# A change to a kernel

A Trainium2 kernel in Tile for eight cores. Each change is traced through the code before it is run; then its result is given, and at the end why.

## The inputs

From the reference program:

~~~python
kernel_name = 'mk_xattn_ffn_d1_seqx_r2_4c7ecb'
~~~

The reference program's inputs, by name, type and shape, before any split over the cores:

~~~text
x: bfloat16 [16, 512, 512]
ctx_1024: bfloat16 [16, 77, 512]
L0_xattn_w_sim: bfloat16 [1536]
L0_xattn_b_sim: bfloat16 [1]
L0_xattn_W_qv: bfloat16 [2048, 512]
L0_xattn_b_qv: bfloat16 [512]
L0_ffn_W1: bfloat16 [512, 2048]
L0_ffn_b1: bfloat16 [2048]
L0_ffn_quantum_phases: bfloat16 [2048]
L0_ffn_quantum_weights_real: bfloat16 [2048]
L0_ffn_quantum_weights_imag: bfloat16 [2048]
L0_ffn_W2: bfloat16 [2048, 512]
L0_ffn_b2: bfloat16 [512]
~~~

## The kernel

This version passes the check below.

~~~python
import math
import concourse.tile as tile
from concourse import bass, mybir
from concourse.libnrt import (
    PhysicalAddress,
    get_dma_mask_from_physical,
    logical_to_physical_core_id,
)
from concourse.masks import make_identity
BF = mybir.dt.bfloat16
F32 = mybir.dt.float32
I32 = mybir.dt.int32
I16 = mybir.dt.int16
ALU = mybir.AluOpType
ACTF = mybir.ActivationFunctionType
AX = mybir.AxisListType
NB = 2
S = 512
D = 512
J = 77
F = 2048
T = 4
K = 4
M = 16
EPS = 1e-5
TURN = 65536.0
UNIT = TURN / (2.0 * math.pi)
RAD = (2.0 * math.pi / TURN) * (1.0 - 3e-7)
def input_shard_spec():
    c = ("core_a", "core_b", "hbm")
    return {"x": (c, None, None), "ctx_1024": (c, None, None)}
def kernel(tc, ins, outs):
    nc = tc.nc
    x, ctx = ins["x"], ins["ctx_1024"]
    out = outs[0]
    w_sim, b_qv = ins["L0_xattn_w_sim"], ins["L0_xattn_b_qv"]
    W_qv, W1, W2 = ins["L0_xattn_W_qv"], ins["L0_ffn_W1"], ins["L0_ffn_W2"]
    b1, b2 = ins["L0_ffn_b1"], ins["L0_ffn_b2"]
    th, wr, wi = (
        ins["L0_ffn_quantum_phases"],
        ins["L0_ffn_quantum_weights_real"],
        ins["L0_ffn_quantum_weights_imag"],
    )
    from contextlib import ExitStack
    es = ExitStack()
    const = es.enter_context(tc.tile_pool(name="const", bufs=1))
    wk = es.enter_context(tc.tile_pool(name="wk", bufs=2))
    ff = es.enter_context(tc.tile_pool(name="ff", bufs=3))
    ps_h = es.enter_context(tc.tile_pool(name="ps_h", bufs=4, space=bass.MemoryType.PSUM))
    ps_a = es.enter_context(tc.tile_pool(name="ps_a", bufs=3, space=bass.MemoryType.PSUM))
    ps_t = es.enter_context(tc.tile_pool(name="ps_t", bufs=1, space=bass.MemoryType.PSUM))
    groups = [(i, 0, D) for i in range(6)]
    groups += [(i, c, c + D // 2) for i in (6, 7) for c in (0, D // 2)]
    landD = [nc.dram_tensor(f"land{i}", [8, 128, D], BF) for i in range(T)]
    landS = const.tile([128, T, 7, D], BF, name="landS")
    def landing(i, rank, c0, c1):
        if i < T:
            return landD[i][rank, :, c0:c1]
        return landS[:, i - T, rank - 1, c0:c1]
    with es, tc.collective(
        replica_groups=[list(range(8))], shared_outs=[a[:] for a in landD] + [landS[:]], sems=len(groups)
    ) as cc:
        xs = [const.tile([128, T, D], BF, name=f"xs{b}") for b in range(NB)]
        hq = [const.tile([J, D], BF, name=f"hq{b}") for b in range(NB)]
        wq = const.tile([128, 4, K, D], BF, name="wq")
        w1 = const.tile([128, K, F], BF, name="w1")
        w2 = const.tile([128, M, D], BF, name="w2")
        prm = const.tile([64, 128], BF, name="prm")
        wsr = const.tile([12, 128], BF, name="wsr")
        b2t = const.tile([128, D], BF, name="b2t")
        hqWs = [const.tile([J + 1, D], BF, name=f"hqW{b}") for b in range(NB)]
        ATs = [const.tile([J + 1, S], BF, name=f"AT{b}") for b in range(NB)]
        xv = [x[b].rearrange("(t p) d -> p t d", p=128) for b in range(NB)]
        for t in range(T):
            nc.sync.dma_start(out=xs[0][:, t, :], in_=xv[0][:, t, :])
            if t == 1:
                nc.sync.dma_start(out=hq[0][:], in_=ctx[0])
                nc.sync.dma_start(
                    out=wsr[:], in_=w_sim.rearrange("(m p) -> m p", p=128)
                )
        wqv = W_qv.rearrange("(g k p) n -> p g k n", g=4, p=128)
        nc.sync.dma_start(out=wq[:, 1], in_=wqv[:, 1])
        nc.sync.dma_start(out=hq[1][:], in_=ctx[1])
        for b in range(NB):
            nc.sync.dma_start(out=hqWs[b][J : J + 1, :], in_=b_qv[:].unsqueeze(0))
        nc.sync.dma_start(out=wq[:, 2], in_=wqv[:, 2])
        nc.sync.dma_start(out=xs[1][:], in_=xv[1])
        for g in (3, 0):
            nc.sync.dma_start(out=wq[:, g], in_=wqv[:, g])
        for i, v in enumerate((th, wr, wi, b1)):
            nc.sync.dma_start(
                out=prm[16 * i : 16 * i + 16, :],
                in_=v.rearrange("(m p) -> m p", p=128),
            )
        nc.sync.dma_start(out=b2t[:], in_=b2[:].partition_broadcast(128))
        w1v = W1.rearrange("(k p) f -> p k f", p=128)
        for q in range(4):
            nc.sync.dma_start(
                out=w1[:, :, q * 512 : (q + 1) * 512],
                in_=w1v[:, :, q * 512 : (q + 1) * 512],
            )
        w2v = W2.rearrange("(m p) n -> p m n", p=128)
        for q in range(4):
            nc.sync.dma_start(
                out=w2[:, q * 4 : (q + 1) * 4, :], in_=w2v[:, q * 4 : (q + 1) * 4, :]
            )
        ident = const.tile([128, 128], BF, name="ident")
        make_identity(nc, ident[:])
        ones = const.tile([128, 512], BF, name="ones")
        nc.vector.memset(ones[:], 1.0)
        epsT = const.tile([128, 1], F32, name="epsT")
        nc.vector.memset(epsT[:], EPS)
        nc.scalar.preload_act_table_set("natural_log_exp_and_others")
        mhalf = const.tile([128, T], F32, name="mhalf")
        nc.vector.memset(mhalf[:], -0.5)
        for b in range(NB):
            nc.gpsimd.memset(ATs[b][:], 1.0)
        def warm(n):
            wp = ps_h.tile([128, S], F32, name="wp", tag="h")
            for i in range(n):
                nc.tensor.matmul(
                    wp[:], lhsT=ones[:, 0:128], rhs=ones[:], start=True, stop=True
                )
        warm(6)
        wcol = const.tile([128, 12], F32, name="wcol")
        w2c = const.tile([128, K], BF, name="w2c")
        def sim_params():
            pw = ps_a.tile([128, 12], BF, name="pw", tag="acc")
            nc.tensor.transpose(pw[:], wsr[:], ident[:12, :12])
            nc.scalar.copy(wcol[:], pw[:])
            nc.scalar.copy(w2c[:], pw[:, 4:8])
        prmT = const.tile([128, 64], F32, name="prmT")
        phb = const.tile([128, M], F32, name="phb")
        gg = const.tile([128, M], F32, name="gg")
        b1T = prmT[:, 48:64]
        sc = const.tile([128, 2 * M], F32, name="sc")
        phs = const.tile([128, 2 * M], I32, name="phs")
        def ffn_params():
            pp = ps_t.tile([128, 64], BF, name="pp", tag="tp")
            nc.tensor.transpose(pp[:], prm[:], ident[:64, :64])
            nc.scalar.copy(prmT[:], pp[:])
            thT = prmT[:, 0:M]
            ph = phs[:].rearrange("p (a m) -> p a m", a=2)
            nc.gpsimd.tensor_scalar(
                ph[:, 0], thT, UNIT, 0.0, op0=ALU.mult, op1=ALU.add
            )
            nc.gpsimd.tensor_scalar(
                ph[:, 1], thT, UNIT, TURN / 4, op0=ALU.mult, op1=ALU.add
            )
            ph16 = phs[:].bitcast(I16)[:, 0 : 4 * M : 2]
            phf = const.tile([128, M], F32, name="phf")
            nc.gpsimd.tensor_copy(phf[:], ph16[:, 0:M])
            nc.gpsimd.tensor_scalar_mul(phb[:], b1T, 0.1 * UNIT)
            nc.gpsimd.tensor_add(phb[:], phb[:], phf[:])
        def ffn_gain():
            wrT, wiT = prmT[:, M : 2 * M], prmT[:, 2 * M : 3 * M]
            ph16 = phs[:].bitcast(I16)[:, 0 : 4 * M : 2]
            nc.scalar.activation(sc[:], ph16, ACTF.Sin, scale=RAD)
            g2 = const.tile([128, M], F32, name="g2")
            nc.gpsimd.tensor_mul(gg[:], sc[:, M : 2 * M], wrT)
            nc.gpsimd.tensor_mul(g2[:], sc[:, 0:M], wiT)
            nc.gpsimd.tensor_add(gg[:], gg[:], g2[:])
            nc.gpsimd.tensor_mul(gg[:], gg[:], wiT)
            nc.gpsimd.tensor_scalar_mul(gg[:], gg[:], 0.1)
        def rstd(mv, rs, a, b):
            ve = wk.tile([128, T], F32, name="ve")
            nc.gpsimd.tensor_scalar_add(ve[:, a:b], mv[:, a:b, 1], EPS)
            nc.gpsimd.tensor_tensor(
                rs[:, a:b], ve[:, a:b], mhalf[:, a:b], op=ALU.pow
            )
        def bstat(src):
            st_ = wk.tile([128, 6], F32, name="st_", bufs=4)
            nc.vector.bn_stats(st_[:], src)
            return st_
        def stats(mv, ts, src):
            sts = [bstat(src(t)) for t in ts]
            for t, st_ in zip(ts, sts):
                nc.vector.bn_aggr(mv[:, t, :], st_[:])
        def evac(eng, dst, src):
            if eng is nc.scalar:
                nc.scalar.copy(dst, src)
            else:
                eng.tensor_copy(dst, src)
        def transpose_in(src, dst, t, eng, alt=False):
            pool, tag = {False: (ps_t, "tp"), True: (ps_h, "h"), "a": (ps_a, "acc")}[alt]
            tp = pool.tile([128, K, 128], BF, name="tp", tag=tag)
            for k in range(K):
                nc.tensor.transpose(
                    tp[:, k, :], src[:, k * 128 : (k + 1) * 128], ident[:]
                )
            evac(eng, dst[:, :, t * 128 : (t + 1) * 128], tp[:])
        st = [dict() for _ in range(NB)]
        for b in range(NB):
            q = st[b]
            for n, shape, dt in (
                ("mv", [128, T, 2], F32),
                ("rs", [128, T], F32),
                ("hqT", [128, K, J], BF),
                ("G", [128, K, J], BF),
                ("srow", [1, T, J], BF),
                ("nmx", [128, T], F32),
                ("ex", [128, T, J], BF),
                ("rsum", [128, T], F32),
                ("An", [128, T, J], BF),
                ("e", [128, T], BF),
                ("ngm", [128, 1], F32),
                ("hcs", [128, K], F32),
                ("x1", [128, T, D], F32),
                ("mv2", [128, T, 2], F32),
                ("rs2", [128, T], F32),
            ):
                q[n] = const.tile(shape, dt, name=f"{n}{b}")
            scr = const.tile([128, M, S], BF, name=f"scr{b}")
            q["scr"] = scr
            q["xn"] = scr[:, 0:4, :]
            q["xnT"] = scr[:, 4:8, :]
            q["Wp"] = scr[:, 8:12, :]
            q["z"] = q["xn2T"] = scr[:, 12:16, :]
        def tok_stats(b, ts):
            stats(st[b]["mv"], ts, lambda t: xs[b][:, t, :])
        def tok_ln(b, a, e):
            lv = wk.tile([128, T], F32, name="lvt", bufs=4)
            nc.scalar.activation(
                lv[:, a:e], st[b]["mv"][:, a:e, 1], ACTF.Ln, bias=epsT[:]
            )
            st[b]["lv"] = lv
        def tok_exp(b, a, e):
            nc.scalar.activation(
                st[b]["rs"][:, a:e], st[b]["lv"][:, a:e], ACTF.Exp, scale=-0.5
            )
        def tok_rstd(b, a, e):
            tok_ln(b, a, e)
            tok_exp(b, a, e)
        asum = const.tile([128, 1], F32, name="asum")
        amean = const.tile([128, 1], F32, name="amean")
        assq = const.tile([128, 1], F32, name="assq")
        alv = const.tile([128, 1], F32, name="alv")
        def a_sum(b, t):
            junk = wk.tile([128, D], BF, name="junk")
            nc.scalar.activation(
                junk[:], xs[b][:, t, :], ACTF.Identity, accum_out=asum[:]
            )
        def a_mean():
            nc.scalar.mul(amean[:], asum[:], -1.0 / D)
        def a_ssq(b, t):
            junk = wk.tile([128, D], BF, name="junk")
            nc.scalar.activation(
                junk[:], xs[b][:, t, :], ACTF.Square, bias=amean[:], accum_out=assq[:]
            )
        def a_rstd(b, t):
            nc.scalar.activation(alv[:], assq[:], ACTF.Ln, scale=1.0 / D, bias=epsT[:])
            nc.scalar.activation(
                st[b]["rs"][:, t : t + 1], alv[:], ACTF.Exp, scale=-0.5
            )
        def a_apply(b, t):
            nc.vector.tensor_scalar(
                st[b]["xn"][:, t, :],
                xs[b][:, t, :],
                amean[:],
                st[b]["rs"][:, t : t + 1],
                op0=ALU.add,
                op1=ALU.mult,
            )
        def tok_apply(b, t):
            mv, rs, xn = (st[b][n] for n in ("mv", "rs", "xn"))
            nc.vector.tensor_scalar(
                xn[:, t, :],
                xs[b][:, t, :],
                mv[:, t, 0:1],
                rs[:, t : t + 1],
                op0=ALU.subtract,
                op1=ALU.mult,
            )
        def tok_T(b, t, eng, alt=False):
            transpose_in(st[b]["xn"][:, t, :], st[b]["xnT"], t, eng, alt)
        def ctx_side(b):
            ctx_hp(b)
            ctx_ev(b)
        def ctx_hp(b):
            pool, tag = (ps_h, "h") if b else (ps_t, "tp")
            hp = pool.tile([128, K, J + 1], BF, name="hp", tag=tag)
            for k in range(K):
                nc.tensor.transpose(
                    hp[:, k, 0:J], hq[b][:, k * 128 : (k + 1) * 128], ident[:J, :J]
                )
            st[b]["hp"] = hp
        def ctx_ev(b):
            hqT, G = st[b]["hqT"], st[b]["G"]
            nc.scalar.copy(hqT[:], st[b]["hp"][:, :, 0:J])
            for k in range(K):
                nc.gpsimd.tensor_scalar(
                    G[:, k, :],
                    hqT[:, k, :],
                    wcol[:, 8 + k : 9 + k],
                    wcol[:, k : k + 1],
                    op0=ALU.mult,
                    op1=ALU.add,
                )
        def ctx_row(b):
            ctx_rowmm(b)
            ctx_rowev(b)
        def ctx_rowmm(b):
            hqT = st[b]["hqT"]
            sp = ps_h.tile([1, J], F32, name="sp", tag="h")
            for k in range(K):
                nc.tensor.matmul(
                    sp[:],
                    lhsT=w2c[:, k : k + 1],
                    rhs=hqT[:, k, :],
                    start=(k == 0),
                    stop=(k == K - 1),
                )
            st[b]["sp"] = sp
        def ctx_rowev(b):
            nc.scalar.copy(
                st[b]["srow"][:], st[b]["sp"][:].unsqueeze(1).to_broadcast([1, T, J])
            )
        def ctx_w2(b, a=0, e=K, ev=True):
            if a == 0:
                st[b]["hw"] = ps_h.tile([J, D], F32, name="hw", tag="h")
            hw = st[b]["hw"]
            for k in range(a, e):
                nc.tensor.matmul(
                    hw[:],
                    lhsT=st[b]["hqT"][:, k, :],
                    rhs=wq[:, 1, k, :],
                    start=(k == 0),
                    stop=(k == K - 1),
                )
            if e == K and ev:
                ctx_w2ev(b)
        def ctx_w2ev(b):
            nc.scalar.copy(hqWs[b][0:J, :], st[b]["hw"][:])
        def simil(b, h):
            G, srow, xnT = (st[b][n] for n in ("G", "srow", "xnT"))
            sim = ps_h.tile([128, 2, 128], F32, name="sim", tag="h")
            nc.tensor.matmul(
                sim[:, :, 0:J], lhsT=ones[0:1, 0:128], rhs=srow[:, 0:2, :],
                start=True, stop=False,
            )
            for i in range(2):
                t = 2 * h + i
                for k in range(K):
                    nc.tensor.matmul(
                        sim[:, i, 0:J],
                        lhsT=xnT[:, k, t * 128 : (t + 1) * 128],
                        rhs=G[:, k, :],
                        start=False,
                        stop=(i == 1 and k == K - 1),
                    )
            st[b][f"sim{h}"] = sim
        def smax(b, h):
            smax_max(b, h)
            smax_exp(b, h)
        def smax_max(b, h):
            sim, nmx = st[b][f"sim{h}"], st[b]["nmx"]
            nc.vector.tensor_reduce(
                nmx[:, 2 * h : 2 * h + 2],
                sim[:, :, 0:J],
                axis=AX.X,
                op=ALU.max,
                negate=True,
            )
        def smax_exp(b, h):
            sim, nmx, ex, rsum = (st[b][n] for n in (f"sim{h}", "nmx", "ex", "rsum"))
            for i in range(2):
                t = 2 * h + i
                nc.scalar.activation(
                    ex[:, t, :],
                    sim[:, i, 0:J],
                    ACTF.Exp,
                    bias=nmx[:, t : t + 1],
                    accum_out=rsum[:, t : t + 1],
                )
        def gmax(b):
            m1 = wk.tile([128, 1], BF, name="m1")
            nc.vector.tensor_reduce(m1[:], st[b]["nmx"][:], axis=AX.X, op=ALU.min)
            st[b]["m1"] = m1
        def gmaxT(b):
            m1 = st[b]["m1"]
            pool, tag = (ps_h, "h") if b else (ps_t, "tp")
            mp = pool.tile([1, 128], BF, name="mp", tag=tag)
            nc.tensor.transpose(mp[:], m1[:], ident[:])
            st[b]["mp"] = mp
        def gmax2(b):
            mg = wk.tile([1, 1], BF, name="mg")
            nc.vector.tensor_reduce(mg[:], st[b]["mp"][:], axis=AX.X, op=ALU.min)
            st[b]["mg"] = mg
        def gmax3(b):
            pool, tag = ps_a, "acc"
            mb = pool.tile([128, 1], F32, name="mb", tag=tag)
            nc.tensor.matmul(
                mb[:], lhsT=ones[0:1, 0:128], rhs=st[b]["mg"][:],
                start=True, stop=True,
            )
            nc.vector.tensor_copy(st[b]["ngm"][:], mb[:])
            nc.scalar.activation(
                st[b]["e"][:], st[b]["nmx"][:], ACTF.Exp,
                scale=-1.0, bias=st[b]["ngm"][:],
            )
        def arecip(b, h):
            rinv = wk.tile([128, 2], F32, name="rinv", bufs=4)
            nc.vector.reciprocal(rinv[:], st[b]["rsum"][:, 2 * h : 2 * h + 2])
            st[b][f"rinv{h}"] = rinv
        def anorm(b, h):
            ts = slice(2 * h, 2 * h + 2)
            rinv = st[b][f"rinv{h}"]
            nc.vector.tensor_tensor(
                st[b]["An"][:, ts, :],
                st[b]["ex"][:, ts, :],
                rinv[:].unsqueeze(2).to_broadcast([128, 2, J]),
                op=ALU.mult,
            )
        def attn_t(b, h, pool, tag, eng):
            An = st[b]["An"]
            ap_ = pool.tile([J, 2, 128], BF, name="ap_", tag=tag)
            for i in range(2):
                nc.tensor.transpose(ap_[:, i, :], An[:, 2 * h + i, :], ident[:])
            evac(
                eng,
                ATs[b][0:J, h * 256 : (h + 1) * 256],
                ap_[:].rearrange("j t p -> j (t p)"),
            )
        def pooled(b):
            xn, e = st[b]["xn"], st[b]["e"]
            hc = ps_h.tile([128, 8], F32, name="hc", tag="h")
            for k in range(K):
                for t in range(T):
                    nc.tensor.matmul(
                        hc[:, k : k + 1],
                        lhsT=xn[:, t, k * 128 : (k + 1) * 128],
                        rhs=e[:, t : t + 1],
                        start=(t == 0),
                        stop=(t == T - 1),
                    )
            for t in range(T):
                nc.tensor.matmul(
                    hc[:, 4:5],
                    lhsT=ones[:, 0:128],
                    rhs=e[:, t : t + 1],
                    start=(t == 0),
                    stop=(t == T - 1),
                )
            zi = wk.tile([128, 1], F32, name="zi")
            nc.vector.reciprocal(zi[:], hc[:, 4:5])
            nc.vector.tensor_scalar_mul(st[b]["hcs"][:], hc[:, 0:4], zi[:])
        def wprep(b, k, pool=False):
            Wp, hcs = st[b]["Wp"], st[b]["hcs"]
            w4 = wk.tile([128, D], BF, name="w4", bufs=4)
            if pool:
                nc.gpsimd.tensor_scalar(
                    w4[:], wq[:, 3, k, :], hcs[:, k : k + 1], 1.0,
                    op0=ALU.mult, op1=ALU.mult,
                )
            else:
                nc.scalar.activation(
                    w4[:], wq[:, 3, k, :], ACTF.Identity, scale=hcs[:, k : k + 1]
                )
            st[b][f"w4{k}"] = w4
        def wadd(b, k, eng=nc.vector):
            eng.tensor_add(
                st[b]["Wp"][:, k, :], st[b][f"w4{k}"][:], wq[:, 0, k, :]
            )
        def qmm(b, k):
            pool, tag = (ps_h, "h") if b or k % 2 else (ps_a, "acc")
            qp = pool.tile([128, S], F32, name="qp", tag=tag)
            nc.tensor.matmul(
                qp[:],
                lhsT=hq[b][:, k * 128 : (k + 1) * 128],
                rhs=ATs[b][0:J, :],
                start=True,
                stop=True,
            )
            if k % 2:
                qs = wk.tile([128, S], BF, name="qs")
                nc.scalar.copy(qs[:], qp[:])
                qp = qs
            st[b][f"qp{k}"] = qp
        def zmul(b, k):
            nc.vector.tensor_mul(
                st[b]["z"][:, k, :], st[b]["xnT"][:, k, :], st[b][f"qp{k}"][:]
            )
        def mix_head(b, t, pool=ps_a, tag="acc"):
            acc = pool.tile([128, D], F32, name="acc", tag=tag)
            ts = slice(t * 128, (t + 1) * 128)
            nc.tensor.matmul(
                acc[:], lhsT=ATs[b][:, ts], rhs=hqWs[b][:], start=True, stop=False
            )
            st[b][f"acc{t}"] = acc
        def mix_body(b, t, ks=range(K)):
            z, acc = st[b]["z"], st[b][f"acc{t}"]
            ts = slice(t * 128, (t + 1) * 128)
            for k in ks:
                nc.tensor.matmul(
                    acc[:], lhsT=z[:, k, ts], rhs=wq[:, 2, k, :],
                    start=False, stop=False,
                )
        def mix_z(b, t, pool=ps_a, tag="acc"):
            mix_head(b, t, pool, tag)
            mix_body(b, t)
        def qmmh(b, h, p, pool, tag):
            qp = pool.tile([128, 2, 256], F32, name="qph", tag=tag)
            for i in range(2):
                k = 2 * p + i
                nc.tensor.matmul(
                    qp[:, i, :],
                    lhsT=hq[b][:, k * 128 : (k + 1) * 128],
                    rhs=ATs[b][0:J, h * 256 : (h + 1) * 256],
                    start=True,
                    stop=True,
                )
            if p:
                qs = wk.tile([128, 2, 256], BF, name="qsh")
                nc.scalar.copy(qs[:], qp[:])
                qp = qs
            st[b][f"qph{h}{p}"] = qp
        def zmulh(b, h, p):
            ks, cs = slice(2 * p, 2 * p + 2), slice(h * 256, (h + 1) * 256)
            nc.vector.tensor_mul(
                st[b]["z"][:, ks, cs], st[b]["xnT"][:, ks, cs], st[b][f"qph{h}{p}"][:]
            )
        def mix_w(b, t):
            xnT, Wp, acc = st[b]["xnT"], st[b]["Wp"], st[b][f"acc{t}"]
            ts = slice(t * 128, (t + 1) * 128)
            for k in range(K):
                nc.tensor.matmul(
                    acc[:], lhsT=xnT[:, k, ts], rhs=Wp[:, k, :],
                    start=False, stop=(k == K - 1),
                )
        def resid(b, t):
            x1 = st[b]["x1"]
            nc.vector.tensor_add(x1[:, t, :], st[b][f"acc{t}"][:], xs[b][:, t, :])
        def rstats(b, t):
            x1 = st[b]["x1"]
            stats(st[b]["mv2"], [t], lambda t: x1[:, t, :])
        def n2_rstd(b, a, e):
            rstd(st[b]["mv2"], st[b]["rs2"], a, e)
            n2_shift(b, a, e)
        sm2 = const.tile([128, T], F32, name="sm2")
        nm2 = const.tile([128, T], F32, name="nm2")
        sq2 = const.tile([128, T], F32, name="sq2")
        nmrs = [const.tile([128, T], F32, name=f"nmr{b}") for b in range(NB)]
        def resid0(t):
            nc.vector.scalar_tensor_tensor(
                st[0]["x1"][:, t, :],
                st[0][f"acc{t}"][:],
                1.0,
                xs[0][:, t, :],
                op0=ALU.mult,
                op1=ALU.add,
                accum_out=sm2[:, t : t + 1],
            )
        def mean0(t):
            nc.scalar.mul(nm2[:, t : t + 1], sm2[:, t : t + 1], -1.0 / D)
        def ssq0(t):
            junk = wk.tile([128, D], BF, name="junk")
            nc.scalar.activation(
                junk[:],
                st[0]["x1"][:, t, :],
                ACTF.Square,
                bias=nm2[:, t : t + 1],
                accum_out=sq2[:, t : t + 1],
            )
        def rstd0(a, e):
            lv = wk.tile([128, T], F32, name="lv")
            nc.scalar.activation(
                lv[:, a:e], sq2[:, a:e], ACTF.Ln, scale=1.0 / D, bias=epsT[:]
            )
            nc.scalar.activation(
                st[0]["rs2"][:, a:e], lv[:, a:e], ACTF.Exp, scale=-0.5
            )
        def n2_shift(b, a, e):
            rs2, nmr = st[b]["rs2"][:, a:e], nmrs[b][:, a:e]
            if b:
                mean = st[b]["mv2"][:, a:e, 0]
                nc.gpsimd.tensor_mul(nmr, mean, rs2)
                nc.gpsimd.tensor_scalar(
                    nmr, nmr, -1.0, 1.0, op0=ALU.mult, op1=ALU.mult
                )
            else:
                nc.gpsimd.tensor_mul(nmr, nm2[:, a:e], rs2)
        def n2_apply(b, t):
            xn2 = wk.tile([128, D], BF, name="xn2", bufs=4)
            nc.gpsimd.tensor_scalar(
                xn2[:],
                st[b]["x1"][:, t, :],
                st[b]["rs2"][:, t : t + 1],
                nmrs[b][:, t : t + 1],
                op0=ALU.mult,
                op1=ALU.add,
            )
            st[b][f"xn2{t}"] = xn2
        def n2_applyv(t):
            xn2 = wk.tile([128, D], BF, name="xn2", bufs=4)
            nc.vector.tensor_scalar(
                xn2[:],
                st[0]["x1"][:, t, :],
                nm2[:, t : t + 1],
                st[0]["rs2"][:, t : t + 1],
                op0=ALU.add,
                op1=ALU.mult,
            )
            st[0][f"xn2{t}"] = xn2
        def n2_T(b, t, eng, alt=False):
            transpose_in(st[b][f"xn2{t}"][:], st[b]["xn2T"], t, eng, alt)
        def add_b2(b):
            x1 = st[b]["x1"]
            for t in range(T):
                nc.gpsimd.tensor_add(x1[:, t, :], x1[:, t, :], b2t[:])
        acts = [const.tile([128, M, S], BF, name="act0"), st[0]["scr"]]
        pend = []
        def f1_sin(q):
            b, m, c0, c1, n, h, yi = q
            w = c1 - c0
            sn = ff.tile([128, n, w], BF, name="sn")
            nc.scalar.activation(
                sn[:].rearrange("p n w -> p (n w)"),
                yi[:].rearrange("p n w -> p (n w)").bitcast(I16)[:, 0 : 2 * S : 2],
                ACTF.Sin,
                scale=RAD,
            )
            u = ff.tile([128, n, w], BF, name="u")
            for i in range(n):
                nc.vector.scalar_tensor_tensor(
                    u[:, i, :],
                    sn[:, i, :],
                    gg[:, m + i : m + i + 1],
                    h[:, i, :],
                    op0=ALU.mult,
                    op1=ALU.add,
                )
            return (b, m, c0, c1, n, u)
        def f1_relu(q):
            b, m, c0, c1, n, u = q
            for i in range(n):
                nc.vector.tensor_scalar(
                    acts[b][:, m + i, c0:c1],
                    u[:, i, :],
                    b1T[:, m + i : m + i + 1],
                    0.0,
                    op0=ALU.add,
                    op1=ALU.max,
                )
        def f1_advance():
            a1, a2 = (pend + [None, None])[:2]
            nxt = f1_sin(a1) if a1 is not None else None
            if a2 is not None:
                f1_relu(a2)
            return nxt
        def f1_push(q):
            nxt = f1_advance()
            pend[:] = [q, nxt]
        def f1_flush():
            while any(q is not None for q in pend):
                f1_push(None)
        def ffn1(b, m0, m1, c0=0, c1=S):
            xn2T = st[b]["xn2T"]
            w = c1 - c0
            n = S // w
            for m in range(m0, m1, n):
                h = ps_h.tile([128, n, w], F32, name="h", tag="h")
                yi = ff.tile([128, n, w], I32, name="yi")
                for i in range(n):
                    for k in range(K):
                        nc.tensor.matmul(
                            h[:, i, :],
                            lhsT=w1[:, k, (m + i) * 128 : (m + i + 1) * 128],
                            rhs=xn2T[:, k, c0:c1],
                            start=(k == 0),
                            stop=(k == K - 1),
                        )
                for i in range(n):
                    nc.scalar.activation(
                        yi[:, i, :],
                        h[:, i, :],
                        ACTF.Identity,
                        scale=0.1 * UNIT,
                        bias=phb[:, m + i : m + i + 1],
                    )
                if n == 1:
                    f1_push((b, m, c0, c1, n, h, yi))
                else:
                    f1_flush()
                    f1_relu(f1_sin((b, m, c0, c1, n, h, yi)))
        ys = const.tile([128, 8, D], BF, name="ys")
        def ffn2(b, t, parts=1):
            x1 = st[b]["x1"]
            w = D // parts
            for c in range(0, D, w):
                acc = ps_a.tile([128, w], F32, name="acc2", tag="acc")
                for m in range(M):
                    nc.tensor.matmul(
                        acc[:],
                        lhsT=acts[b][:, m, t * 128 : (t + 1) * 128],
                        rhs=w2[:, m, c : c + w],
                        start=(m == 0),
                        stop=(m == M - 1),
                    )
                    if parts == 1 and m % 4 == 3 and m < M - 1:
                        yield
                nc.vector.tensor_add(
                    ys[:, b * T + t, c : c + w], acc[:], x1[:, t, c : c + w]
                )
            yield
        def chain(*gens):
            for g in gens:
                yield from g
        def take(g, n):
            for _ in range(n):
                next(g)
        V, A = nc.vector, nc.scalar
        E = mybir.EngineType
        with tc.manual_schedule(engines={E.PE, E.Activation, E.DVE, E.Pool}):
            tok_stats(0, [0, 1])
            sim_params()
            tok_ln(0, 0, 2)
            ctx_side(0)
            tok_exp(0, 0, 2)
            warm(2)
            s2 = bstat(xs[0][:, 2, :])
            a_sum(0, 3)
            tok_apply(0, 0)
            nc.vector.bn_aggr(st[0]["mv"][:, 2, :], s2[:])
            tok_apply(0, 1)
            tok_T(0, 0, V)
            ctx_rowmm(0)
            tok_ln(0, 2, 3)
            a_mean()
            tok_exp(0, 2, 3)
            ctx_rowev(0)
            a_ssq(0, 3)
            tok_T(0, 1, V, True)
            tok_apply(0, 2)
            a_rstd(0, 3)
            warm(2)
            simil(0, 0)
            smax(0, 0)
            a_apply(0, 3)
            tok_T(0, 2, V)
            ctx_w2(0, 0, 2)
            ctx_hp(1)
            tok_T(0, 3, A, True)
            ctx_w2(0, 2, 4)
            ctx_ev(1)
            arecip(0, 0)
            anorm(0, 0)
            attn_t(0, 0, ps_t, "tp", V)
            simil(0, 1)
            smax_max(0, 1)
            gmax(0)
            qmmh(0, 0, 0, ps_a, "acc")
            qmmh(0, 0, 1, ps_a, "acc")
            smax_exp(0, 1)
            zmulh(0, 0, 0)
            gmaxT(0)
            mix_head(0, 0)
            gmax2(0)
            zmulh(0, 0, 1)
            mix_body(0, 0, (0, 1))
            gmax3(0)
            arecip(0, 1)
            anorm(0, 1)
            mix_body(0, 0, (2, 3))
            attn_t(0, 1, ps_t, "tp", V)
            pooled(0)
            qmmh(0, 1, 0, ps_h, "h")
            qmmh(0, 1, 1, ps_h, "h")
            zmulh(0, 1, 0)
            zmulh(0, 1, 1)
            mix_z(0, 1)
            wprep(0, 0)
            wprep(0, 3, True)
            wprep(0, 2, True)
            wprep(0, 1)
            wadd(0, 2, nc.gpsimd)
            a_sum(1, 3)
            wadd(0, 3)
            wadd(0, 0)
            wadd(0, 1)
            mix_z(0, 2)
            a_mean()
            ctx_rowmm(1)
            ctx_rowev(1)
            ctx_w2(1, 0, 4, False)
            a_ssq(1, 3)
            ctx_w2ev(1)
            a_rstd(1, 3)
            tok_stats(1, [0, 1, 2])
            tok_rstd(1, 0, 3)
            a_apply(1, 3)
            mix_w(0, 0)
            mix_w(0, 1)
            for t in range(3):
                tok_apply(1, t)
            tok_T(1, 3, A, True)
            tok_T(1, 0, V)
            tok_T(1, 1, A, True)
            tok_T(1, 2, V, True)
            resid0(0)
            simil(1, 0)
            simil(1, 1)
            smax(1, 0)
            smax(1, 1)
            gmax(1)
            resid0(1)
            mix_w(0, 2)
            gmaxT(1)
            ffn_params()
            mean0(0)
            mean0(1)
            ssq0(0)
            ssq0(1)
            mix_z(0, 3)
            arecip(1, 0)
            arecip(1, 1)
            anorm(1, 0)
            anorm(1, 1)
            gmax2(1)
            resid0(2)
            mean0(2)
            ssq0(2)
            rstd0(0, 3)
            attn_t(1, 0, ps_t, "tp", V)
            attn_t(1, 1, ps_h, "h", V)
            mix_w(0, 3)
            n2_shift(0, 0, 3)
            n2_apply(0, 0)
            n2_apply(0, 1)
            n2_apply(0, 2)
            resid0(3)
            for k in range(K):
                qmm(1, k)
            zmul(1, 0)
            zmul(1, 1)
            mean0(3)
            ssq0(3)
            gmax3(1)
            rstd0(3, 4)
            zmul(1, 2)
            zmul(1, 3)
            mix_head(1, 0)
            mix_body(1, 0, (0, 1))
            n2_T(0, 0, V)
            mix_body(1, 0, (2, 3))
            n2_applyv(3)
            n2_T(0, 1, V, True)
            pooled(1)
            wprep(1, 0, True)
            wprep(1, 1, True)
            wprep(1, 2)
            wprep(1, 3)
            n2_T(0, 2, V)
            n2_T(0, 3, V, True)
            mix_z(1, 1)
            ffn_gain()
            ffn1(0, 0, 1)
            for k in range(K):
                wadd(1, k)
            ffn1(0, 1, 2)
            mix_z(1, 2)
            ffn1(0, 2, 3)
            mix_w(1, 0)
            resid(1, 0)
            ffn1(0, 3, 4)
            mix_w(1, 1)
            rstats(1, 0)
            resid(1, 1)
            ffn1(0, 4, 5)
            mix_z(1, 3)
            rstats(1, 1)
            n2_rstd(1, 0, 2)
            n2_apply(1, 0)
            n2_apply(1, 1)
            ffn1(0, 5, 6)
            mix_w(1, 2)
            resid(1, 2)
            ffn1(0, 6, 7)
            mix_w(1, 3)
            rstats(1, 2)
            resid(1, 3)
            ffn1(0, 7, 8)
            rstats(1, 3)
            n2_rstd(1, 2, 4)
            n2_apply(1, 2)
            n2_apply(1, 3)
            add_b2(0)
            add_b2(1)
            ffn1(0, 8, 9)
            n2_T(1, 0, A)
            ffn1(0, 9, 11)
            n2_T(1, 1, V, "a")
            ffn1(0, 11, 14)
            n2_T(1, 2, A, "a")
            ffn1(0, 14, 15)
            n2_T(1, 3, V)
            ffn1(0, 15, 16)
            f = chain(*(ffn2(0, t) for t in range(T)), ffn2(1, 0), ffn2(1, 1))
            for p in range(8):
                ffn1(1, 2 * p, 2 * p + 2, 0, 256)
                if p >= 2:
                    take(f, 2)
            take(f, 2)
            ffn1(1, 0, 2, 256, 512)
            take(f, 2)
            for p in range(1, 8):
                ffn1(1, 2 * p, 2 * p + 2, 256, 512)
                if p < 7:
                    take(f, 1)
            take(f, 2)
            for _ in chain(ffn2(1, 2, 2), ffn2(1, 3, 2)):
                pass
        ov = out.rearrange("(r b) (t p) d -> r (b t) p d", r=8, p=128)
        for arm in tc.SwitchCoreId(
            [mybir.EngineType.Pool, mybir.EngineType.SP], n=256
        ):
            rank = arm.logical % 8
            if rank == 0:
                root = arm.logical
                rp = arm.pa.phys
                inc = 0
                for r in range(1, 8):
                    ps = logical_to_physical_core_id(
                        root + r, arm.node_id_4, trn_type="TRN2"
                    )
                    inc += get_dma_mask_from_physical(ps, rp).bit_count()
                cc.wait_entry_barrier(
                    synchronizes=[a[:] for a in landD] + [landS[:]]
                )
                for g, (i, c0, c1) in enumerate(groups):
                    nc.sync.dma_start(out=ov[0, i, :, c0:c1], in_=ys[:, i, c0:c1])
                    if i < T:
                        cc.wait_inc(cc.sems[g], inc, acquire=[landD[i][:]])
                        nc.sync.dma_start(out=ov[1:8, i], in_=landD[i][1:8])
                    else:
                        src = landS[:, i - T, :, c0:c1]
                        cc.wait_inc(cc.sems[g], inc, acquire=[src])
                        nc.sync.dma_start(
                            out=ov[1:8, i, :, c0:c1].rearrange("r p d -> p r d"),
                            in_=src,
                        )
            else:
                rp = logical_to_physical_core_id(
                    arm.logical - rank, arm.node_id_4, trn_type="TRN2"
                )
                mask = get_dma_mask_from_physical(arm.pa.phys, rp)
                pa = PhysicalAddress.from_phys(rp, node_id=arm.pa.node_id)
                for g, (i, c0, c1) in enumerate(groups):
                    cc.remote_dma(
                        landing(i, rank, c0, c1),
                        ys[:, i, c0:c1],
                        remote_sem=cc.sems[g],
                        pid=pa.pnc,
                        routing_id=pa.rid,
                        dma_engine_mask=mask,
                    )
~~~

## The check

Each version is built for the chip and then run in the instruction-level simulator with its race detector on. The run must end, and the outputs must be finite and agree with the reference within bounds. A version can fail by a data race, a semaphore race, a deadlock, NaN or inf, wrong values, a read of memory that it has not written, or a refusal by the build. The simulator fills memory that was never written with NaN and refuses most reads of bytes that still belong to an earlier tile. Tile gives a tile its slot at its first write; tiles of one tag take their slots in the order in which the code first writes them, while other ready work may be reordered; a deadlock over slots is found when the kernel is built.

## Change 1, to the kernel above

~~~diff
--- before.py
+++ after.py
@@ -46,9 +46,18 @@
     const = es.enter_context(tc.tile_pool(name="const", bufs=1))
     wk = es.enter_context(tc.tile_pool(name="wk", bufs=2))
     ff = es.enter_context(tc.tile_pool(name="ff", bufs=3))
-    ps_h = es.enter_context(tc.tile_pool(name="ps_h", bufs=4, space=bass.MemoryType.PSUM))
-    ps_a = es.enter_context(tc.tile_pool(name="ps_a", bufs=3, space=bass.MemoryType.PSUM))
-    ps_t = es.enter_context(tc.tile_pool(name="ps_t", bufs=1, space=bass.MemoryType.PSUM))
+    banks = es.enter_context(tc.tile_pool(name="banks", bufs=1, space=bass.MemoryType.PSUM))
+    class Ring:
+        def __init__(self, tags):
+            self.tags, self.n = tags, 0
+        def tile(self, shape, dt, name, tag=None):
+            self.n += 1
+            return banks.tile(
+                shape, dt, name=name, tag=self.tags[(self.n - 1) % len(self.tags)]
+            )
+    ps_h = Ring(["b0", "b1", "b2", "b3"])
+    ps_a = Ring(["b4", "b5", "b6"])
+    ps_t = Ring(["b7"])
     groups = [(i, 0, D) for i in range(6)]
     groups += [(i, c, c + D // 2) for i in (6, 7) for c in (0, D // 2)]
     landD = [nc.dram_tensor(f"land{i}", [8, 128, D], BF) for i in range(T)]
~~~

### Trace

1. The diff has one hunk. It removes the three PSUM pools `ps_h` (bufs=4), `ps_a` (bufs=3) and `ps_t` (bufs=1). It adds one pool `banks` with bufs=1 and a class `Ring` whose `tile` ignores the passed tag and uses `self.tags[(self.n - 1) % len(self.tags)]`. `ps_h` becomes b0..b3, `ps_a` becomes b4..b6, `ps_t` becomes b7. No semaphore, shape or index elsewhere changes.

2. Space and call form. Eight tags with one slot each, padded to one bank, make eight banks, and PSUM has eight per partition. The largest tile is `[128, 512]` F32, 2048 bytes, exactly one bank. Every call on the rings passes shape, dtype, `name=` and `tag=`, also where `pool` is picked from a dict or passed to `attn_t`, `qmmh` and `mix_head`, so the new signature accepts each. This closes on the signature `def tile(self, shape, dt, name, tag=None)`.

3. What the rotation means. Before, a tile of tag "acc" could take whichever of three slots was free. Now the n-th `ps_a` tile takes one fixed bank, and must wait for the release of tile n-3 even if another bank is idle. Question: is every tile n-3 (n-4 for `ps_h`) read for the last time before tile n is first written, in the order the engines run?

4. Order. The body stands in `with tc.manual_schedule(engines={E.PE, E.Activation, E.DVE, E.Pool})`. Its implementation is not printed; its name and the engine set indicate that those engines keep written order. The steps below take PE in that order.

5. `ps_h` by hand, up to the middle of batch 0:
 - 1 b0 `warm(6)`; 2 b1 `warm(2)`; 3 b2 `sp`; 4 b3 `tp` of `tok_T(0, 1, V, True)`; 5 b0 `warm(2)`; 6 b1 `sim0`.
 - 7 b2 `hw`: `sp` was read by `ctx_rowev(0)` earlier. 8 b3 `hp` of batch 1: the `tp` was evacuated. 9 b0 `tp` of `tok_T(0, 3, A, True)`.
 - 10 b1 `sim1`: `sim0` was read for the last time in `smax(0, 0)`.
 - 11 b2 `hc`: `hw` was copied by `ctx_w2ev`, inside `ctx_w2(0, 2, 4)`. 12 b3 `qph10`: `hp` was copied by `ctx_ev(1)`. 13 b0 `qph11`.
 The `ps_h` ring has no cycle so far.

6. `ps_t` has one tag and one slot, as its pool had one slot. Its sequence is unchanged, so rotation adds no new wait there.

7. `ps_a` by hand:
 - 1 b4 `pw` in `sim_params`, read by the two scalar copies.
 - 2 b5 `qph00` from `qmmh(0, 0, 0, ps_a, "acc")`, read by `zmulh(0, 0, 0)`.
 - 3 b6 `qph01`, copied at once to `qs`.
 - 4 b4 `acc0` from `mix_head(0, 0)`; `pw` is long read. This tile stays open: `mix_body` and later `mix_w(0, 0)` accumulate into it, and `resid0(0)` reads it.
 - 5 b5 `mb` in `gmax3(0)`: `zmulh(0, 0, 0)` stands earlier. `mb` is read right away by `nc.vector.tensor_copy(st[b]["ngm"][:], mb[:])`.
 - 6 b6 `acc1` from `mix_z(0, 1)`.
 - 7 b4 `acc2` from `mix_z(0, 2)`.
 Between items 4 and 7 no further `ps_a` call occurs: `gmaxT(0)` and `attn_t(0, 1, ps_t, "tp", V)` use b7, while `pooled(0)` and `qmmh(0, 1, ..., ps_h, "h")` use the other ring.

8. Item 7 examined. Tag b4 has one slot, held by `acc0`. The written order is `mix_z(0, 2)`, then the batch 1 context work, then `mix_w(0, 0)`, `mix_w(0, 1)`, and later `resid0(0)`. So the first matmul of `acc2`, `acc[:], lhsT=ATs[b][:, ts], rhs=hqWs[b][:], start=True`, waits for the release of `acc0`. That release needs `resid0(0)` on DVE, which needs the matmuls of `mix_w(0, 0)` on PE, which stand behind the waiting matmul on the same PE queue. The Trainium skill's page on TensorE says that MATMULs start and complete in program order and only weight loads are pulled ahead, so the hardware cannot slip past either. The cycle is closed.

9. Did the old pool avoid this? With three free slots, `acc0` and `acc1` held two and `mb` had been released, so `acc2` took the slot of `mb`. Here b5, where `mb` lay, is idle, but the ring does not offer it until the next call.

10. Could reordering save it? `mix_w(0, 0)` needs only `Wp` and `xnT`, so a free scheduler could advance it. PE is in the manual set, which leaves no such freedom on the printed reading.

11. Remaining places, briefly. `ps_a` after that: `acc3` b5 after `mb`; `mb` of batch 1 b6 after `resid0(1)`; `acc` of (1,0) b4 after `resid0(2)`; (1,1) b5 after `resid0(3)`; (1,2) b6; (1,3) b4 after `resid(1, 0)`. All fit. In `ps_h`, `qp0` b2 and `qp2` b0 are read by `zmul` before `n2_T(0, 1, V, True)` and `n2_T(0, 3, V, True)` reuse those banks. In `ffn1`, each `h` is read at the latest by the next push, one tile later, within four. These close.

12. Weighing. One fault stands: `acc2` needs b4 while `acc0` occupies it, and freeing it needs PE work written afterwards. It does not depend on data or timing. Since a deadlock over slots is found when the kernel is built, the forecast is that the build reports it before any simulation. The only doubt is the unprinted `manual_schedule`.

Verdict before the run: it deadlocks (chance of passing: 4 in 100).

### Result

The version deadlocked.

~~~text
concourse.bass_interp.DeadlockException: Deadlock detected!
Tile acc_436 (needed by I-437, InstMatmult from kernel.py::495) is waiting for a slot of tag 'b4' of pool 'banks' (bufs=1); all of that tag's slots are held by acc_362.
If the tiles on a line above must be live at the same time, raise bufs= for their tag or give some of them another tag.
Core 0, ins I-438, InstMatmult from kernel.py::503 deadlocked waiting for instruction I-437, InstMatmult from kernel.py::495 to start in instruction I-438
Core 0, ins I-439, InstMatmult from kernel.py::503 deadlocked waiting for instruction I-438, InstMatmult from kernel.py::503 to start in instruction I-439
Core 0, ins I-440, InstMatmult from kernel.py::503 deadlocked waiting for instruction I-439, InstMatmult from kernel.py::503 to start in instruction I-440
Core 0, ins I-444, InstMatmult from kernel.py::315 deadlocked waiting for instruction I-441, InstMatmult from kernel.py::503 to start in instruction I-444
Core 0, ins I-445, InstMatmult from kernel.py::315 deadlocked waiting for instruction I-444, InstMatmult from kernel.py::315 to start in instruction I-445
Core 0, ins I-446, InstMatmult from kernel.py::315 deadlocked waiting for instruction I-445, InstMatmult from kernel.py::315 to start in instruction I-446
Core 0, ins I-448, InstTensorCopy from kernel.py::324 deadlocked waiting for instruction I-447, InstMatmult from kernel.py::315 to complete in instruction I-448
Core 0, ins I-450, InstMatmult from kernel.py::332 deadlocked waiting for instruction I-447, InstMatmult from kernels/tile
~~~

## Trying a fix

Step 8 found this: `acc_436`, needed by I-437, is the tile of `mix_z(0, 2)`, and `acc_362`, holding 'b4', is that of `mix_head(0, 0)`. A repair can keep `mb` of batch 0 from using a turn of the three-bank ring; b7 is free there.

~~~diff
--- before.py
+++ after.py
@@ -397,5 +397,5 @@
             st[b]["mg"] = mg
         def gmax3(b):
-            pool, tag = ps_a, "acc"
+            pool, tag = (ps_a, "acc") if b else (ps_t, "tp")
             mb = pool.tile([128, 1], F32, name="mb", tag=tag)
             nc.tensor.matmul(
~~~

The three open accumulators now take b4, b5 and b6; the fourth takes b4 after `resid0(0)`. The batch 1 `mb` and accumulators follow on b5, b6, b4, b5, b6, each after its bank's last reader. On b7, `mp` is read by `gmax2(0)` before `mb`, and `mb` is copied before `attn_t(0, 1, ...)`. The `ps_h` order recounts without a cycle. Eight banks remain. The doubt left is an uncounted later tile. Chance of passing: 94 in 100.

The patched version passed the check.

The pass confirms that moving batch 0's `mb` to b7 cures the fault for the check; the patched version was not run on a chip. The fixed banks and their rotation stay. Given up is the `ps_a` place of that one tile: it now shares b7, where `attn_t(0, 1, ps_t, "tp", V)` takes its tile after the copy of `mb`. That PE work already follows `anorm(0, 1)` on DVE. The recount shows no further place to mend.

## Why change 1 failed

The deciding rule comes from the message and the code: a tag with one slot cannot serve two tiles that are live together, even while another tag's bank is idle. Before the change, `ps_a` had three interchangeable slots, so a new tile took whichever was free, and the read-out `mb` left its slot to the third accumulator.

On a chip. The build stops while the instructions are being ordered, so no program exists and nothing reaches a chip.

The trace in hindsight. Steps 7, 8 and 9 decided it, and they hold on the bank count, the cycle and the free slot of the old pool. One detail of step 7 is wrong: `gmaxT(0)` is written before `mix_head(0, 0)`, not between items 4 and 7; it uses b7 either way, so the count stands. Steps 4 and 10 rested on the unprinted `manual_schedule`; the message, with its PE instructions waiting in a row on earlier ones, bears out that PE kept written order. The `ps_h` reuses of steps 5 and 11 ran in the patched version, whose rotation there is unchanged. The `ps_a` places of step 11 agree with the code for the failing version, but the patch shifts them by one bank, so the pass tests the shifted sequence and not that one.

To carry over. When a PSUM pool of several slots becomes fixed banks handed out in turn, list which bank each call gets and check that the last use of its previous tile does not depend on work that an engine in written order does after the new first write. A tile may stay open across later calls, as `acc0` does in the patched version; the deadlock comes when the rotation returns to its bank and its last use depends on such later work, even while another bank is idle.
